# A change to a kernel

A Trainium2 kernel in Tile for eight cores. Each change is traced through the code before it is run; then its result is given, and at the end why.

## The inputs

From the reference program:

~~~python
kernel_name = 'mk_decoder_preln_d1_seqx_r8_2707fd'
~~~

The reference program's inputs, by name, type and shape, before any split over the cores:

~~~text
x: bfloat16 [16, 128, 256]
fside_S2_0: bfloat16 [128]
ctx_2048: bfloat16 [16, 128, 256]
L0_attn_W_Q: bfloat16 [16, 256, 128]
L0_attn_b_Q: bfloat16 [16, 128]
L0_attn_W_K: bfloat16 [16, 256, 128]
L0_attn_b_K: bfloat16 [16, 128]
L0_attn_W_V: bfloat16 [16, 256, 128]
L0_attn_b_V: bfloat16 [16, 128]
L0_attn_W_O: bfloat16 [16, 128, 256]
L0_attn_b_O: bfloat16 [256]
L0_xattn_k: bfloat16 [16, 256]
L0_ffn_gate_w: bfloat16 [16, 256]
L0_ffn_expert_gate_up: bfloat16 [16, 352, 256]
L0_ffn_expert_down: bfloat16 [16, 256, 176]
L0_ffn_shared_gate_up: bfloat16 [1408, 256]
L0_ffn_shared_down: bfloat16 [256, 704]
L0_ffn_shared_gate_vec: bfloat16 [1, 256]
~~~

## The kernel

This version passes the check below.

~~~python
from contextlib import ExitStack
import ml_dtypes
import numpy as np
import concourse.bass as bass
from concourse import mybir
BF = mybir.dt.bfloat16
F32 = mybir.dt.float32
ACT = mybir.ActivationFunctionType
ALU = mybir.AluOpType
AX = mybir.AxisListType
BFN = ml_dtypes.bfloat16
AXES = ("core_a", "core_b", "hbm")
EPS = 1e-5
GROUP = [list(range(8))]
def input_shard_spec():
    return {
        "x": (AXES, None, None),
        "ctx_2048": (AXES, None, None),
        "L0_ffn_expert_gate_up": (AXES, None, None),
        "L0_ffn_shared_gate_up": (AXES, None),
    }
def _tables():
    f = np.arange(64)
    inv = 1.0 / 10000.0 ** (2 * f / 128.0)
    ang = np.outer(inv, np.arange(128))
    s0 = 128.0 ** -0.25
    cos, sin = np.tile(np.cos(ang) * s0, (2, 2)), np.tile(np.sin(ang) * s0, (2, 2))
    rope = np.concatenate([cos, sin, -sin, cos], 1)
    ident = np.eye(128)
    q = np.arange(128) % 64
    mask_a = np.where(np.arange(64)[None, :] <= q[:, None], 0.0, -1e30)
    mask_b = np.where(np.arange(128)[None, :] <= 64 + q[:, None], 0.0, -1e30)
    bd = np.kron(np.eye(16), np.ones((8, 8)))
    z = np.zeros((128, 184))
    for b in range(2):
        for j in range(8):
            z[b * 64 + j * 8:b * 64 + j * 8 + 8, 56 + b * 64 + j] = 1.0
    const = np.concatenate([ident, mask_a, mask_b, bd, z, rope], 1)
    ex = np.kron(np.eye(16), np.ones((1, 8)))
    return const.astype(BFN), ex.astype(BFN)
def kernel(tc, ins, outs):
    nc = tc.nc
    out = outs[0]
    x, ctxi, fside = ins["x"], ins["ctx_2048"], ins["fside_S2_0"]
    WQ, WK, WV, WO = (ins["L0_attn_W_" + s] for s in "QKVO")
    bQ, bK, bV, bO = (ins["L0_attn_b_" + s] for s in "QKVO")
    kx = ins["L0_xattn_k"]
    gw, egu, edn = ins["L0_ffn_gate_w"], ins["L0_ffn_expert_gate_up"], ins["L0_ffn_expert_down"]
    sgu, sdn, svec = ins["L0_ffn_shared_gate_up"], ins["L0_ffn_shared_down"], ins["L0_ffn_shared_gate_vec"]
    const_np, ex_np = _tables()
    const_d = nc.inline_tensor(const_np, name="const_tab")
    exp_d = nc.inline_tensor(ex_np, name="exp_tab")
    kpad_d = nc.dram_tensor("kpad_d", [16, 384], BF)
    sy, pe, ve, sc, gp = nc.sync, nc.tensor, nc.vector, nc.scalar, nc.gpsimd
    with ExitStack() as es:
        P1 = es.enter_context(tc.tile_pool(name="p1", bufs=1))
        W = es.enter_context(tc.tile_pool(name="work", bufs=2))
        PS = es.enter_context(tc.tile_pool(name="ps", bufs=2, space=bass.MemoryType.PSUM))
        xnat = P1.tile([128, 2, 256], BF, name="xnat")
        sy.dma_start(out=xnat[:], in_=x[:, :, :].rearrange("b q c -> q b c"))
        NC = const_np.shape[1]
        const = P1.tile([128, 632], BF, name="const")
        sc.dma_start(out=const[:], in_=const_d[:, 0:632])
        ident = const[:, 0:128]
        mask_a = const[:, 128:192]
        mask_b = const[:, 192:320]
        bd = const[:, 320:448]
        zsel = const[:, 448:632]
        brow2 = P1.tile([8, 2, 256], BF, name="brow2")
        for i, bsrc in enumerate((bQ, bK)):
            sc.dma_start(out=brow2[:, i, :], in_=bsrc[:, :].rearrange("(a b) d -> a (b d)", b=2))
        kf = P1.tile([16, 256], BF, name="kf")
        sc.dma_start(out=kf[:], in_=kx[:, :])
        ropet = P1.tile([128, 1024], BF, name="ropet")
        sc.dma_start(out=ropet[:], in_=const_d[:, 632:1656])
        rope = ropet[:].rearrange("p (e c t) -> p e c t", e=2, c=2)
        kz = P1.tile([16, 384], BF, name="kz")
        gp.memset(kz[:], 0.0)
        gp.tensor_copy(out=kz[:, 0:256], in_=kf[:, 255::-1])
        gp.dma_start(out=kpad_d[:, :], in_=kz[:])
        wqk = [P1.tile([128, 2, 2, 4, 128], BF, name=f"wqk{g}", tag=f"wqk{g}") for g in range(4)]
        wq, wk = [w[:, 0] for w in wqk], [w[:, 1] for w in wqk]
        wv = [P1.tile([128, 4, 2, 128], BF, name=f"wv{g}") for g in range(4)]
        w1r = P1.tile([88, 8, 256], BF, name="w1r", tag="w1r")
        s1r = P1.tile([88, 2, 256], BF, name="s1r")
        def ldqk(dst, src, g):
            for k in range(2):
                sy.dma_start(out=dst[g][:, k],
                             in_=src[g * 4:(g + 1) * 4].rearrange("n (p k) d -> k p n d", k=2)[k])
        def ldv(g):
            sy.dma_start(out=wv[g][:].rearrange("p n k d -> p n (k d)"),
                         in_=WV[g * 4:(g + 1) * 4].rearrange("n (p k) d -> p n (k d)", k=2))
        for h in range(2):
            for g in (2 * h, 2 * h + 1):
                ldqk(wq, WQ, g)
                ldqk(wk, WK, g)
            if h == 0:
                brow = P1.tile([16, 128], BF, name="brow")
                sy.dma_start(out=brow[:], in_=bV[:, :])
            if h == 1:
                sy.dma_start(out=w1r[:], in_=egu[:, :, :].rearrange("e r c -> (e r) c").rearrange("(a p) c -> p a c", p=88))
                sy.dma_start(out=s1r[:], in_=sgu[:, :].rearrange("(a p) c -> p a c", p=88))
            ldv(2 * h)
            ldv(2 * h + 1)
        cx = P1.tile([128, 2, 256], BF, name="cx")
        xres = P1.tile([128, 2, 256], BF, name="xres")
        for dst, src in ((cx, ctxi), (xres, x)):
            for b in range(2):
                sy.dma_start(out=dst[b * 64:(b + 1) * 64], in_=src[b].rearrange("(t q) c -> q t c", t=2))
        fs = P1.tile([128, 2], BF, name="fs")
        for b in range(2):
            sy.dma_start(out=fs[b * 64:(b + 1) * 64, :], in_=fside[:].rearrange("(t q) -> q t", t=2))
        wo = P1.tile([128, 16, 256], BF, name="wo")
        for h in range(2):
            sy.dma_start(out=wo[:, h * 8:(h + 1) * 8], in_=WO[h * 8:(h + 1) * 8].rearrange("n d m -> d n m"))
        bo_r = P1.tile([1, 256], BF, name="bo_r")
        sy.dma_start(out=bo_r[:], in_=bO[:].unsqueeze(0))
        tt = P1.tile([128, 16, 256], BF, name="tt")
        kb = kpad_d[:, :]
        x1r = P1.tile([128, 16, 256], BF, name="x1r")
        for h in range(2):
            sy.dma_start(out=tt[:, h * 8:(h + 1) * 8],
                         in_=bass.AP(tensor=kb.tensor, offset=kb.offset + h * 8 * 384, ap=[[1, 128], [384, 8], [1, 256]]))
        for b in range(2):
            for j in range(8):
                p0 = b * 64 + j * 8
                sy.dma_start(out=x1r[p0:p0 + 8, :, :], in_=ctxi[b].rearrange("(h i) l -> i h l", i=8))
        gr = P1.tile([17, 256], BF, name="gr")
        sy.dma_start(out=gr[0:16, :], in_=gw[:, :])
        sy.dma_start(out=gr[16:17, :], in_=svec[:, :])
        expm = P1.tile([16, 128], BF, name="expm")
        sy.dma_start(out=expm[:], in_=exp_d[:, :])
        w2r = [P1.tile([128, 16, 176], BF, name=f"w2r{hb}", tag=f"wqk{hb}") for hb in range(2)]
        for hb in range(2):
            sy.dma_start(out=w2r[hb][:], in_=edn[:, hb * 128:(hb + 1) * 128, :].rearrange("e p i -> p e i"))
        s2r = P1.tile([128, 2, 704], BF, name="s2r")
        sy.dma_start(out=s2r[:], in_=sdn[:, :].rearrange("(h p) i -> p h i", p=128))
        ones = P1.tile([1, 256], BF, name="ones")
        ve.memset(ones[:], 1.0)
        mhalf = P1.tile([128, 1], F32, name="mhalf")
        gp.memset(mhalf[:], -0.5)
        def layernorm(src, dst):
            st = W.tile([128, 6], F32, tag="lnst", name="lnst")
            mv = W.tile([128, 2], F32, tag="lnmv", name="lnmv")
            ve.bn_stats(out=st[:], in_=src)
            ve.bn_aggr(out=mv[:], in_=st[:])
            r2 = W.tile([128, 1], F32, tag="lnr2", name="lnr2")
            ve.tensor_scalar(out=mv[:, 1:2], in0=mv[:, 1:2], scalar1=EPS, scalar2=None, op0=ALU.add)
            gp.tensor_tensor(out=r2[:], in0=mv[:, 1:2], in1=mhalf[:], op=ALU.pow)
            ve.tensor_scalar(out=dst, in0=src, scalar1=mv[:, 0:1], scalar2=r2[:, 0:1],
                             op0=ALU.subtract, op1=ALU.mult)
        def mtile(shape, tag="m", dt=F32, bufs=None):
            return PS.tile(shape, dt, tag=tag, name="ps_" + tag, **({"bufs": bufs} if bufs else {}))
        bsb = P1.tile([128, 2, 2, 8], F32, name="bsb")
        ptb = mtile([128, 32], "tp", BF)
        for i in range(2):
            for eo in range(2):
                pe.transpose(ptb[:, (i * 2 + eo) * 8:(i * 2 + eo + 1) * 8], brow2[:, i, eo::2], ident[0:8, 0:8])
        ve.tensor_copy(out=bsb[:].rearrange("p a b c -> p (a b c)"), in_=ptb[:])
        xnT = P1.tile([128, 2, 2, 128], BF, name="xnT")
        for b in range(2):
            xn = W.tile([128, 256], BF, tag="xn")
            layernorm(xnat[:, b, :], xn[:])
            pt = mtile([128, 2, 128], "tp", BF)
            for k in range(2):
                pe.transpose(pt[:, k, :], xn[:, k::2], ident)
            ve.tensor_copy(out=xnT[:, :, b, :], in_=pt[:])
        qkr = P1.tile([128, 2, 8, 2, 256], BF, name="qkr")
        qr, kr = qkr[:, 0], qkr[:, 1]
        def proj_qk(pr):
            g, o = pr // 2, (pr % 2) * 2
            for i, wt in enumerate((wq, wk)):
                pq = mtile([128, 2, 256], "acc" if i else "m")
                for eo in range(2):
                    for k in range(2):
                        lw = wt[g][:, k].rearrange("p n d -> p (n d)")[:, o * 128 + eo:(o + 2) * 128:2]
                        pe.matmul(pq[:, eo, :], lhsT=lw, rhs=xnT[:, k].rearrange("p b q -> p (b q)"),
                                  start=(k == 0), stop=(k == 1))
                eo_s = W.tile([128, 2, 256], BF, tag="eo", bufs=3, name="eo")
                for eo in range(2):
                    sc.activation(out=eo_s[:, eo, :], in_=pq[:, eo, :], func=ACT.Identity,
                                  bias=bsb[:, i, eo, pr:pr + 1], scale=1.0)
                ab = W.tile([128, 2, 2, 256], BF, tag="ab", bufs=3, name="ab")
                ve.tensor_tensor(out=ab[:], in0=eo_s[:].unsqueeze(2).to_broadcast([128, 2, 2, 256]), in1=rope,
                                 op=ALU.mult)
                abf = ab[:].rearrange("p e c t -> p e (c t)")
                eng = gp if i == 1 else ve
                eng.tensor_tensor(out=qkr[:, i, pr].rearrange("p c t -> p (c t)"), in0=abf[:, 0], in1=abf[:, 1],
                                  op=ALU.add)
        vs = P1.tile([128, 2, 16, 128], BF, name="vs")
        def proj_v(g):
            for b in range(2):
                pv = mtile([128, 512], "acc" if b else "m")
                for k in range(2):
                    pe.matmul(pv[:], lhsT=xnT[:, k, b, :], rhs=wv[g][:, :, k, :], start=(k == 0), stop=(k == 1))
                (ve.tensor_copy if b else sc.copy)(out=vs[:, b, g * 4:(g + 1) * 4, :], in_=pv[:].rearrange("p (n d) -> p n d", n=4))
        mine_e = P1.tile([128, 4, 352], BF, name="mine_e")
        mine_s = P1.tile([128, 2, 176], BF, name="mine_s")
        w1e = P1.tile([128, 4, 8, 352], BF, name="w1e")
        w1s = P1.tile([128, 2, 1472], BF, name="w1s")
        def shard_w1():
            ve.memset(w1s[:, :, 1408:1472], 0.0)
            for k in range(2):
                pt = mtile([128, 880], "tp", BF)
                for e in range(2):
                    for gu in range(2):
                        for h in range(2):
                            c0 = gu * 352 + e * 176 + h * 88
                            pe.transpose(pt[:, c0:c0 + 88], w1r[:, e * 4 + gu * 2 + h, k * 128:(k + 1) * 128],
                                         ident[0:88, 0:88])
                for h in range(2):
                    pe.transpose(pt[:, 704 + h * 88:792 + h * 88], s1r[:, h, k * 128:(k + 1) * 128],
                                 ident[0:88, 0:88])
                ve.tensor_copy(out=mine_e[:, 2 * k:2 * k + 2, :], in_=pt[:, 0:704].rearrange("p (g f) -> p g f", g=2))
                ve.tensor_copy(out=mine_s[:, k, :], in_=pt[:, 704:880])
            w1s_v = w1s[:, :, 0:1408].rearrange("p k (r f) -> p k r f", r=8)
            with tc.collective(replica_groups=GROUP, shared_outs=[w1e[:], w1s[:]], sems=2) as cc:
                r0, r1 = cc.sems
                i0 = cc.remote_dma_broadcast_einops(w1e[:], mine_e[:], remote_sem=r0, repeat="R p a f -> S p a R f")
                i1 = cc.remote_dma_broadcast_einops(w1s_v, mine_s[:], remote_sem=r1, repeat="R p a f -> S p a R f")
                cc.wait_inc(r0, i0, acquire=[w1e[:]])
                cc.wait_inc(r1, i1, acquire=[w1s[:]])
        zT = P1.tile([128, 2, 16, 128], BF, name="zT")
        def attn_group(t, par, prs):
            nh = len(prs)
            L = 64 * (t + 1)
            ps = mtile([128, nh, L], "s")
            mask = mask_a if t == 0 else mask_b
            pe.matmul(ps[:], lhsT=ident, rhs=mask.unsqueeze(1).to_broadcast([128, nh, L]), start=True, stop=False,
                      skip_group_check=True)
            sl = slice(par * 64, par * 64 + 64)
            for u, pr in enumerate(prs):
                for b in range(2):
                    for c in range(2):
                        q0 = b * 128 + t * 64
                        pe.matmul(ps[b * 64:(b + 1) * 64, u, :], lhsT=qr[sl, pr, c, q0:q0 + 64],
                                  rhs=kr[sl, pr, c, b * 128:b * 128 + L], start=False, stop=(c == 1),
                                  skip_group_check=True)
            nm = W.tile([128, 4], F32, tag="nm", name="nm")
            ve.tensor_reduce(out=nm[:], in_=ps[:], axis=AX.X, op=ALU.max, negate=True)
            p_s = W.tile([128, nh, L], BF, tag="p_s", name="p_s", bufs=2)
            rsum = W.tile([128, 4], F32, tag="rsum", name="rsum")
            for u in range(nh):
                sc.activation(out=p_s[:, u, :], in_=ps[:, u, :], func=ACT.Exp, bias=nm[:, u:u + 1], scale=1.0,
                              accum_out=rsum[:, u:u + 1])
            rinv = W.tile([128, 4], F32, tag="rinv", name="rinv")
            ve.reciprocal(out=rinv[:], in_=rsum[:])
            pn = W.tile([128, nh, L], BF, tag="pn", name="pn")
            gp.tensor_tensor(out=pn[:], in0=p_s[:], in1=rinv[:].unsqueeze(2).to_broadcast([128, nh, L]), op=ALU.mult)
            yield
            ptp = mtile([L, nh, 128], "tp", BF)
            for u in range(nh):
                pe.transpose(ptp[:, u, :], pn[:, u, :], ident)
            pT = W.tile([128, 4, 128], BF, tag="pT", name="pT")
            ve.tensor_copy(out=pT[0:L], in_=ptp[:])
            pz = mtile([128, 4, 128], "m")
            for u in range(4):
                n = prs[u] * 2 + par
                for b in range(2):
                    bs = slice(b * 64, (b + 1) * 64)
                    pe.matmul(pz[:, u, bs], lhsT=vs[0:L, b, n, :], rhs=pT[0:L, u, bs], start=True, stop=True)
            n0 = prs[0] * 2 + par
            sc.copy(out=zT[:, t, n0:n0 + 7:2, :], in_=pz[:])
            yield
        skx = P1.tile([128, 2, 256], BF, name="skx")
        x2T = P1.tile([128, 2, 2, 128], BF, name="x2T")
        x2e = P1.tile([128, 2, 2, 128, 8], BF, name="x2e")
        def ctx_ops(t):
            if True:
                gp.tensor_scalar(out=skx[:, t, :], in0=cx[:, t, :], scalar1=fs[:, t:t + 1], scalar2=None, op0=ALU.mult)
                pt = mtile([128, 2, 128], "tp", BF)
                for mb in range(2):
                    pe.transpose(pt[:, mb, :], cx[:, t, mb * 128:(mb + 1) * 128], ident)
                for mb in range(2):
                    ve.tensor_copy(out=x2T[:, t, mb, :].rearrange("p (h b j) -> p b h j", h=8, b=2),
                                   in_=pt[:, mb].rearrange("p (b h j) -> p b h j", b=2, h=8))
                    gp.tensor_copy(out=x2e[:, t, mb], in_=x2T[:, t, mb, :].unsqueeze(2).to_broadcast([128, 128, 8]))
        bor = P1.tile([1, 256], BF, name="bor")
        bvT = P1.tile([128, 16], BF, name="bvT")
        def bor_ops():
            ptv = mtile([128, 16], "tp", BF)
            pe.transpose(ptv[:], brow[:], ident[0:16, 0:16])
            ve.tensor_copy(out=bvT[:], in_=ptv[:])
            pb = mtile([1, 256], "acc")
            for n in range(16):
                pe.matmul(pb[:], lhsT=bvT[:, n:n + 1], rhs=wo[:, n, :], start=(n == 0), stop=False)
            pe.matmul(pb[:], lhsT=ones[:, 0:1], rhs=bo_r[:], start=False, stop=True)
            ve.tensor_copy(out=bor[:], in_=pb[:])
        h1 = P1.tile([128, 2, 256], F32, name="h1")
        h2 = P1.tile([128, 2, 256], F32, name="h2")
        x3T = P1.tile([128, 2, 2, 128], BF, name="x3T")
        kv = P1.tile([128, 2, 16, 8, 8], BF, name="kv", tag="w1r")
        wmix = P1.tile([128, 2, 4, 128], BF, name="wmix")
        gT = P1.tile([128, 2, 17], BF, name="gT")
        vecb = P1.tile([128, 2, 128], BF, name="vecb")
        def gate_ops():
            pt = mtile([128, 2, 18], "tp", BF)
            for k in range(2):
                pe.transpose(pt[:, k, 0:17], gr[:, k * 128:(k + 1) * 128], ident[0:17, 0:17])
            ve.tensor_copy(out=gT[:], in_=pt[:, :, 0:17])
            ve.tensor_copy(out=vecb[:], in_=gT[:, :, 16:17].to_broadcast([128, 2, 128]))
        def hyena(t):
            po = mtile([128, 256], "acc")
            pe.matmul(po[:], lhsT=ones[:, 0:128], rhs=bor[:], start=True, stop=False)
            for n in range(16):
                pe.matmul(po[:], lhsT=zT[:, t, n, :], rhs=wo[:, n, :], start=False, stop=(n == 15))
            ve.tensor_tensor(out=h1[:, t, :], in0=po[:], in1=xres[:, t, :], op=ALU.add)
            v = W.tile([128, 256], BF, tag="v", name="v")
            layernorm(h1[:, t, :], v[:])
            yield
            pt = mtile([128, 2, 128], "tp", BF)
            for mb in range(2):
                pe.transpose(pt[:, mb, :], v[:, mb * 128:(mb + 1) * 128], ident)
            vT = W.tile([128, 2, 128], BF, tag="vT", name="vT")
            for mb in range(2):
                sc.copy(out=vT[:, mb, :].rearrange("p (h b i) -> p b h i", h=8, b=2),
                        in_=pt[:, mb].rearrange("p (b h i) -> p b h i", b=2, h=8))
                ve.tensor_tensor(
                    out=kv[:, mb], in0=x2e[:, t, mb].rearrange("p (a j) i -> p a j i", j=8),
                    in1=vT[:, mb, :].rearrange("p (a i) -> p a i", i=8).unsqueeze(2).to_broadcast([128, 16, 8, 8]),
                    op=ALU.mult)
            sx = W.tile([128, 256], BF, tag="sx", name="sx")
            gp.tensor_tensor(out=sx[:], in0=v[:], in1=skx[:, t, :], op=ALU.mult)
            pd = mtile([128, 256], "m")
            pe.matmul(pd[:], lhsT=bd, rhs=sx[:], start=True, stop=True)
            skc = W.tile([128, 256], BF, tag="skc", name="skc")
            ve.tensor_tensor(out=skc[:], in0=pd[:], in1=cx[:, t, :], op=ALU.mult)
            yield
            pacc = mtile([128, 256], "acc")
            kvv = kv[:].rearrange("p m (h b) j i -> p m h (b j i)", b=2)
            for hh in range(4):
                py = mtile([128, 2, 256], "m")
                for u in range(2):
                    h = hh * 2 + u
                    hg = t * 8 + h
                    pe.matmul(py[:, u, :], lhsT=kvv[:, 0, h, :], rhs=tt[:, hg, 255::-1], start=True, stop=False)
                    pe.matmul(py[:, u, 128:256], lhsT=kvv[:, 1, h, :], rhs=tt[:, hg, 255:127:-1], start=False,
                              stop=True)
                yx = W.tile([128, 2, 256], BF, tag="yx", name="yx")
                ve.tensor_tensor(out=yx[:], in0=py[:], in1=x1r[:, t * 8 + hh * 2:t * 8 + hh * 2 + 2, :], op=ALU.mult)
                for u in range(2):
                    h = hh * 2 + u
                    pe.matmul(pacc[:], lhsT=zsel[:, 56 - 8 * h:184 - 8 * h], rhs=yx[:, u, :], start=(h == 0),
                              stop=False)
                yield
            pe.matmul(pacc[:], lhsT=ident, rhs=skc[:], start=False, stop=True)
            ve.tensor_tensor(out=h2[:, t, :], in0=pacc[:], in1=h1[:, t, :], op=ALU.add)
            x3 = W.tile([128, 256], BF, tag="x3", name="x3")
            layernorm(h2[:, t, :], x3[:])
            pt = mtile([128, 2, 128], "tp", BF)
            for k in range(2):
                pe.transpose(pt[:, k, :], x3[:, k * 128:(k + 1) * 128], ident)
            ve.tensor_copy(out=x3T[:, t], in_=pt[:])
            yield
            pl = mtile([128, 16], "acc")
            for k in range(2):
                pe.matmul(pl[:], lhsT=x3T[:, t, k, :], rhs=gT[:, k, 0:16], start=(k == 0), stop=(k == 1))
            m8 = W.tile([128, 8], F32, tag="m8", name="m8")
            ve.max(out=m8[:], in_=pl[:])
            nh_ = W.tile([128, 1], F32, tag="nh", name="nh")
            ve.tensor_scalar(out=nh_[:], in0=m8[:, 0:1], scalar1=-0.5, scalar2=None, op0=ALU.mult)
            tx = W.tile([128, 16], F32, tag="tx", name="tx")
            sc.activation(out=tx[:], in_=pl[:], func=ACT.Tanh, bias=nh_[:, 0:1], scale=0.5)
            td = W.tile([128, 16], F32, tag="td", name="td")
            ve.tensor_scalar(out=td[:], in0=tx[:], scalar1=-1.0, scalar2=1.0, op0=ALU.mult, op1=ALU.add)
            ex = W.tile([128, 16], F32, tag="ex", name="ex")
            ve.reciprocal(out=td[:], in_=td[:])
            ve.scalar_tensor_tensor(out=ex[:], in0=tx[:], scalar=1.0, in1=td[:], op0=ALU.add, op1=ALU.mult)
            em = W.tile([128, 16], F32, tag="em", name="em")
            es_ = W.tile([128, 1], F32, tag="es", name="es")
            ve.scalar_tensor_tensor(out=em[:], in0=pl[:], scalar=m8[:, 3:4], in1=ex[:], op0=ALU.is_ge, op1=ALU.mult,
                                    accum_out=es_[:])
            cw = W.tile([128, 16], BF, tag="cw", name="cw")
            er = W.tile([128, 1], F32, tag="er", name="er")
            ve.reciprocal(out=er[:], in_=es_[:])
            ve.tensor_scalar(out=cw[:], in0=em[:], scalar1=er[:, 0:1], scalar2=None, op0=ALU.mult)
            ptc = mtile([16, 128], "tp", BF)
            pe.transpose(ptc[:], cw[:], ident)
            cwT = W.tile([16, 128], BF, tag="cwT", name="cwT")
            ve.tensor_copy(out=cwT[:], in_=ptc[:])
            pc = mtile([128, 2, 128], "acc")
            pe.matmul(pc[:, 0, :], lhsT=expm[:], rhs=cwT[:], start=True, stop=True)
            for k in range(2):
                pe.matmul(pc[:, 1, :], lhsT=vecb[:, k, :], rhs=x3T[:, t, k, :], start=(k == 0), stop=(k == 1))
            ve.tensor_copy(out=wmix[:, t, 0:2, :], in_=pc[:, 0:1, :].to_broadcast([128, 2, 128]))
            th = W.tile([128, 128], F32, tag="th", name="th")
            sc.activation(out=th[:], in_=pc[:, 1, :], func=ACT.Tanh, scale=0.5)
            ve.tensor_scalar(out=wmix[:, t, 2:4, :], in0=th[:].unsqueeze(1).to_broadcast([128, 2, 128]),
                             scalar1=0.5, scalar2=0.5, op0=ALU.mult, op1=ALU.add)
            yield
        w2T = P1.tile([128, 28, 256], BF, name="w2T", tag="w2T")
        def w2_ops():
            gp.memset(w2T[64:128, 27, :], 0.0)
            for j0 in range(0, 28, 2):
                pt = mtile([128, 2, 256], "tp", BF)
                for q in range(2):
                    j = j0 + q
                    for hb in range(2):
                        hs = slice(hb * 128, (hb + 1) * 128)
                        if j < 22:
                            src = w2r[hb][:].rearrange("p e (r j) -> p (e r) j", j=22)[:, :, j]
                            pe.transpose(pt[:, q, hs], src, ident)
                        elif j < 27:
                            pe.transpose(pt[:, q, hs], s2r[:, hb, (j - 22) * 128:(j - 21) * 128], ident)
                        else:
                            pe.transpose(pt[0:64, q, hs], s2r[:, hb, 640:704], ident)
                cp = sc.copy
                if j0 < 26:
                    cp(out=w2T[:, j0:j0 + 2, :], in_=pt[:])
                else:
                    cp(out=w2T[:, j0, :], in_=pt[:, 0, :])
                    cp(out=w2T[0:64, j0 + 1, :], in_=pt[0:64, 1, :])
                if j0 % 4 == 2:
                    yield
        def ffn(t):
            py2 = mtile([128, 256], "acc")
            yield
            for j0 in range(0, 28, 4):
                pgt = mtile([128, 4, 128], "m")
                put = mtile([128, 4, 128], "s")
                for gu, dstp in enumerate((pgt, put)):
                    for q in range(4):
                        j = j0 + q
                        for k in range(2):
                            if j < 22:
                                lw = w1e[:, 2 * k + gu].rearrange("p r f -> p (r f)")[:, j::22]
                            else:
                                c0 = gu * 704 + (j - 22) * 128
                                lw = w1s[:, k, c0:c0 + 128]
                            pe.matmul(dstp[:, q, :], lhsT=lw, rhs=x3T[:, t, k, :], start=(k == 0), stop=(k == 1))
                sg = W.tile([128, 4, 128], BF, tag="sg", name="sg")
                sc.activation(out=sg[:], in_=pgt[:], func=ACT.Silu)
                s2 = W.tile([128, 4, 128], BF, tag="s2", name="s2")
                if j0 < 20:
                    wb = wmix[:, t, 0:1, :].to_broadcast([128, 4, 128])
                elif j0 == 20:
                    wb = wmix[:, t]
                else:
                    wb = wmix[:, t, 2:3, :].to_broadcast([128, 4, 128])
                ve.tensor_tensor(out=s2[:], in0=sg[:], in1=wb, op=ALU.mult)
                hT = W.tile([128, 4, 128], BF, tag="hT", name="hT", bufs=3)
                ve.tensor_tensor(out=hT[:], in0=put[:], in1=s2[:], op=ALU.mult)
                for q in range(4):
                    j = j0 + q
                    pe.matmul(py2[:], lhsT=hT[:, q, :], rhs=w2T[:, j, :], start=(j == 0), stop=(j == 27))
                yield
            mine = P1.tile([128, 256], BF, name=f"mine{t}")
            every = P1.tile([128, 8, 256], BF, name=f"every{t}", tag=f"wqk{2 + t}")
            ve.tensor_tensor(out=mine[:], in0=py2[:], in1=h2[:, t, :], op=ALU.add)
            with tc.collective(replica_groups=GROUP, shared_outs=[every[:]], sems=1) as cc:
                (recv,) = cc.sems
                inc = cc.remote_dma_broadcast_einops(every[:], mine[:], remote_sem=recv, repeat="R p f -> S p R f")
                cc.wait_inc(recv, inc, acquire=[every[:]])
            for b in range(2):
                dst = out[:, t * 64:(t + 1) * 64, :].rearrange("(r b) q f -> b q r f", b=2)[b]
                sy.dma_start(out=dst, in_=every[b * 64:(b + 1) * 64, :, :])
            yield
        def step(g, n=1):
            for _ in range(n):
                next(g, None)
        at = {(t, i): attn_group(t, i % 2, [0, 1, 2, 3] if i < 2 else [4, 5, 6, 7]) for t in range(2) for i in range(4)}
        for pr in range(4):
            proj_qk(pr)
        proj_v(0)
        proj_qk(4)
        proj_v(1)
        step(at[0, 0])
        proj_qk(5)
        step(at[0, 1])
        step(at[0, 0])
        proj_qk(6)
        step(at[0, 1])
        proj_qk(7)
        proj_v(2)
        step(at[0, 2])
        shard_w1()
        step(at[0, 3])
        proj_v(3)
        ctx_ops(0)
        step(at[0, 2])
        step(at[0, 3])
        bor_ops()
        step(at[1, 0])
        h0, h1_, w2, f0, f1 = hyena(0), hyena(1), w2_ops(), ffn(0), ffn(1)
        step(h0)
        step(at[1, 1])
        step(at[1, 0])
        step(h0)
        ctx_ops(1)
        step(at[1, 2])
        step(at[1, 1])
        step(h0, 2)
        step(at[1, 3])
        step(at[1, 2])
        step(h0, 2)
        step(at[1, 3])
        gate_ops()
        step(h1_)
        step(h0)
        step(w2)
        step(h0)
        step(w2, 2)
        step(h1_)
        step(f0, 2)
        step(w2)
        for _ in range(8):
            step(h1_)
            step(f0)
            step(w2)
        step(w2, 9)
        step(f0, 9)
        step(h1_, 9)
        step(f1, 20)
~~~

## The check

Each version is built for the chip and then run in the instruction-level simulator with its race detector on. The run must end, and the outputs must be finite and agree with the reference within bounds. A version can fail by a data race, a semaphore race, a deadlock, NaN or inf, wrong values, a read of memory that it has not written, or a refusal by the build. The simulator fills memory that was never written with NaN and refuses most reads of bytes that still belong to an earlier tile. Tile gives a tile its slot at its first write; tiles of one tag take their slots in the order in which the code first writes them, while other ready work may be reordered; a deadlock over slots is found when the kernel is built.

## Change 1, to the kernel above

~~~diff
--- before.py
+++ after.py
@@ -18,6 +18,8 @@
         "ctx_2048": (AXES, None, None),
         "L0_ffn_expert_gate_up": (AXES, None, None),
         "L0_ffn_shared_gate_up": (AXES, None),
+        "L0_ffn_expert_down": (None, AXES, None),
+        "L0_ffn_shared_down": (AXES, None),
     }
 def _tables():
     f = np.arange(64)
@@ -98,6 +100,10 @@
                 brow = P1.tile([16, 128], BF, name="brow")
                 sy.dma_start(out=brow[:], in_=bV[:, :])
             if h == 1:
+                w2sh = P1.tile([32, 3520], BF, name="w2sh", tag="x1r")
+                sy.dma_start(out=w2sh[:, 0:2816].rearrange("p (e i) -> p e i", e=16),
+                             in_=edn[:, :, :].rearrange("e p i -> p e i"))
+                sy.dma_start(out=w2sh[:, 2816:3520], in_=sdn[:, :])
                 sy.dma_start(out=w1r[:], in_=egu[:, :, :].rearrange("e r c -> (e r) c").rearrange("(a p) c -> p a c", p=88))
                 sy.dma_start(out=s1r[:], in_=sgu[:, :].rearrange("(a p) c -> p a c", p=88))
             ldv(2 * h)
@@ -117,7 +123,7 @@
         sy.dma_start(out=bo_r[:], in_=bO[:].unsqueeze(0))
         tt = P1.tile([128, 16, 256], BF, name="tt")
         kb = kpad_d[:, :]
-        x1r = P1.tile([128, 16, 256], BF, name="x1r")
+        x1r = P1.tile([128, 16, 256], BF, name="x1r", tag="x1r")
         for h in range(2):
             sy.dma_start(out=tt[:, h * 8:(h + 1) * 8],
                          in_=bass.AP(tensor=kb.tensor, offset=kb.offset + h * 8 * 384, ap=[[1, 128], [384, 8], [1, 256]]))
@@ -130,11 +136,6 @@
         sy.dma_start(out=gr[16:17, :], in_=svec[:, :])
         expm = P1.tile([16, 128], BF, name="expm")
         sy.dma_start(out=expm[:], in_=exp_d[:, :])
-        w2r = [P1.tile([128, 16, 176], BF, name=f"w2r{hb}", tag=f"wqk{hb}") for hb in range(2)]
-        for hb in range(2):
-            sy.dma_start(out=w2r[hb][:], in_=edn[:, hb * 128:(hb + 1) * 128, :].rearrange("e p i -> p e i"))
-        s2r = P1.tile([128, 2, 704], BF, name="s2r")
-        sy.dma_start(out=s2r[:], in_=sdn[:, :].rearrange("(h p) i -> p h i", p=128))
         ones = P1.tile([1, 256], BF, name="ones")
         ve.memset(ones[:], 1.0)
         mhalf = P1.tile([128, 1], F32, name="mhalf")
@@ -149,10 +150,10 @@
             gp.tensor_tensor(out=r2[:], in0=mv[:, 1:2], in1=mhalf[:], op=ALU.pow)
             ve.tensor_scalar(out=dst, in0=src, scalar1=mv[:, 0:1], scalar2=r2[:, 0:1],
                              op0=ALU.subtract, op1=ALU.mult)
-        def mtile(shape, tag="m", dt=F32, bufs=None):
-            return PS.tile(shape, dt, tag=tag, name="ps_" + tag, **({"bufs": bufs} if bufs else {}))
+        def mtile(shape, tag="m", dt=F32):
+            return PS.tile(shape, dt, tag=tag, name="ps_" + tag, bufs=1 if tag in ("tpa", "tph") else 2)
         bsb = P1.tile([128, 2, 2, 8], F32, name="bsb")
-        ptb = mtile([128, 32], "tp", BF)
+        ptb = mtile([128, 32], "tph", BF)
         for i in range(2):
             for eo in range(2):
                 pe.transpose(ptb[:, (i * 2 + eo) * 8:(i * 2 + eo + 1) * 8], brow2[:, i, eo::2], ident[0:8, 0:8])
@@ -161,7 +162,7 @@
         for b in range(2):
             xn = W.tile([128, 256], BF, tag="xn")
             layernorm(xnat[:, b, :], xn[:])
-            pt = mtile([128, 2, 128], "tp", BF)
+            pt = mtile([128, 2, 128], "tph", BF)
             for k in range(2):
                 pe.transpose(pt[:, k, :], xn[:, k::2], ident)
             ve.tensor_copy(out=xnT[:, :, b, :], in_=pt[:])
@@ -198,10 +199,13 @@
         mine_s = P1.tile([128, 2, 176], BF, name="mine_s")
         w1e = P1.tile([128, 4, 8, 352], BF, name="w1e")
         w1s = P1.tile([128, 2, 1472], BF, name="w1s")
-        def shard_w1():
+        mine_d = P1.tile([128, 28, 32], BF, name="mine_d")
+        w2T = P1.tile([128, 8, 28, 32], BF, name="w2T")
+        def shard_w():
+            gp.memset(mine_d[64:128, 27, :], 0.0)
             ve.memset(w1s[:, :, 1408:1472], 0.0)
             for k in range(2):
-                pt = mtile([128, 880], "tp", BF)
+                pt = mtile([128, 880], "tpa", BF)
                 for e in range(2):
                     for gu in range(2):
                         for h in range(2):
@@ -213,13 +217,22 @@
                                  ident[0:88, 0:88])
                 ve.tensor_copy(out=mine_e[:, 2 * k:2 * k + 2, :], in_=pt[:, 0:704].rearrange("p (g f) -> p g f", g=2))
                 ve.tensor_copy(out=mine_s[:, k, :], in_=pt[:, 704:880])
+            pt = mtile([128, 28, 32], "tpa", BF)
+            for j in range(28):
+                n = 64 if j == 27 else 128
+                src = w2sh[:, j:2816:22] if j < 22 else w2sh[:, 2816 + (j - 22) * 128:2816 + (j - 22) * 128 + n]
+                pe.transpose(pt[0:n, j, :], src, ident[0:32, 0:32])
+            ve.tensor_copy(out=mine_d[:, 0:27, :], in_=pt[:, 0:27, :])
+            ve.tensor_copy(out=mine_d[0:64, 27, :], in_=pt[0:64, 27, :])
             w1s_v = w1s[:, :, 0:1408].rearrange("p k (r f) -> p k r f", r=8)
-            with tc.collective(replica_groups=GROUP, shared_outs=[w1e[:], w1s[:]], sems=2) as cc:
-                r0, r1 = cc.sems
+            with tc.collective(replica_groups=GROUP, shared_outs=[w1e[:], w1s[:], w2T[:]], sems=3) as cc:
+                r0, r1, r2 = cc.sems
                 i0 = cc.remote_dma_broadcast_einops(w1e[:], mine_e[:], remote_sem=r0, repeat="R p a f -> S p a R f")
                 i1 = cc.remote_dma_broadcast_einops(w1s_v, mine_s[:], remote_sem=r1, repeat="R p a f -> S p a R f")
+                i2 = cc.remote_dma_broadcast_einops(w2T[:], mine_d[:], remote_sem=r2, repeat="R p a f -> S p R a f")
                 cc.wait_inc(r0, i0, acquire=[w1e[:]])
                 cc.wait_inc(r1, i1, acquire=[w1s[:]])
+                cc.wait_inc(r2, i2, acquire=[w2T[:]])
         zT = P1.tile([128, 2, 16, 128], BF, name="zT")
         def attn_group(t, par, prs):
             nh = len(prs)
@@ -248,12 +261,12 @@
             pn = W.tile([128, nh, L], BF, tag="pn", name="pn")
             gp.tensor_tensor(out=pn[:], in0=p_s[:], in1=rinv[:].unsqueeze(2).to_broadcast([128, nh, L]), op=ALU.mult)
             yield
-            ptp = mtile([L, nh, 128], "tp", BF)
+            ptp = mtile([L, nh, 128], "tpa", BF)
             for u in range(nh):
                 pe.transpose(ptp[:, u, :], pn[:, u, :], ident)
             pT = W.tile([128, 4, 128], BF, tag="pT", name="pT")
             ve.tensor_copy(out=pT[0:L], in_=ptp[:])
-            pz = mtile([128, 4, 128], "m")
+            pz = mtile([128, 4, 128], "s" if t else "m")
             for u in range(4):
                 n = prs[u] * 2 + par
                 for b in range(2):
@@ -268,7 +281,7 @@
         def ctx_ops(t):
             if True:
                 gp.tensor_scalar(out=skx[:, t, :], in0=cx[:, t, :], scalar1=fs[:, t:t + 1], scalar2=None, op0=ALU.mult)
-                pt = mtile([128, 2, 128], "tp", BF)
+                pt = mtile([128, 2, 128], "tph", BF)
                 for mb in range(2):
                     pe.transpose(pt[:, mb, :], cx[:, t, mb * 128:(mb + 1) * 128], ident)
                 for mb in range(2):
@@ -278,7 +291,7 @@
         bor = P1.tile([1, 256], BF, name="bor")
         bvT = P1.tile([128, 16], BF, name="bvT")
         def bor_ops():
-            ptv = mtile([128, 16], "tp", BF)
+            ptv = mtile([128, 16], "tph", BF)
             pe.transpose(ptv[:], brow[:], ident[0:16, 0:16])
             ve.tensor_copy(out=bvT[:], in_=ptv[:])
             pb = mtile([1, 256], "acc")
@@ -294,21 +307,22 @@
         gT = P1.tile([128, 2, 17], BF, name="gT")
         vecb = P1.tile([128, 2, 128], BF, name="vecb")
         def gate_ops():
-            pt = mtile([128, 2, 18], "tp", BF)
+            pt = mtile([128, 2, 18], "tph", BF)
             for k in range(2):
                 pe.transpose(pt[:, k, 0:17], gr[:, k * 128:(k + 1) * 128], ident[0:17, 0:17])
             ve.tensor_copy(out=gT[:], in_=pt[:, :, 0:17])
             ve.tensor_copy(out=vecb[:], in_=gT[:, :, 16:17].to_broadcast([128, 2, 128]))
         def hyena(t):
             po = mtile([128, 256], "acc")
-            pe.matmul(po[:], lhsT=ones[:, 0:128], rhs=bor[:], start=True, stop=False)
-            for n in range(16):
-                pe.matmul(po[:], lhsT=zT[:, t, n, :], rhs=wo[:, n, :], start=False, stop=(n == 15))
+            for i in range(16):
+                n = (i // 8) * 8 + (i % 4) * 2 + (i // 4) % 2
+                pe.matmul(po[:], lhsT=zT[:, t, n, :], rhs=wo[:, n, :], start=(i == 0), stop=False)
+            pe.matmul(po[:], lhsT=ones[:, 0:128], rhs=bor[:], start=False, stop=True)
             ve.tensor_tensor(out=h1[:, t, :], in0=po[:], in1=xres[:, t, :], op=ALU.add)
             v = W.tile([128, 256], BF, tag="v", name="v")
             layernorm(h1[:, t, :], v[:])
             yield
-            pt = mtile([128, 2, 128], "tp", BF)
+            pt = mtile([128, 2, 128], "tph", BF)
             for mb in range(2):
                 pe.transpose(pt[:, mb, :], v[:, mb * 128:(mb + 1) * 128], ident)
             vT = W.tile([128, 2, 128], BF, tag="vT", name="vT")
@@ -321,7 +335,7 @@
                     op=ALU.mult)
             sx = W.tile([128, 256], BF, tag="sx", name="sx")
             gp.tensor_tensor(out=sx[:], in0=v[:], in1=skx[:, t, :], op=ALU.mult)
-            pd = mtile([128, 256], "m")
+            pd = mtile([128, 256], "tpa" if t else "m")
             pe.matmul(pd[:], lhsT=bd, rhs=sx[:], start=True, stop=True)
             skc = W.tile([128, 256], BF, tag="skc", name="skc")
             ve.tensor_tensor(out=skc[:], in0=pd[:], in1=cx[:, t, :], op=ALU.mult)
@@ -329,7 +343,7 @@
             pacc = mtile([128, 256], "acc")
             kvv = kv[:].rearrange("p m (h b) j i -> p m h (b j i)", b=2)
             for hh in range(4):
-                py = mtile([128, 2, 256], "m")
+                py = mtile([128, 2, 256], ("acc" if hh % 2 else "tpa") if t else "m")
                 for u in range(2):
                     h = hh * 2 + u
                     hg = t * 8 + h
@@ -347,7 +361,7 @@
             ve.tensor_tensor(out=h2[:, t, :], in0=pacc[:], in1=h1[:, t, :], op=ALU.add)
             x3 = W.tile([128, 256], BF, tag="x3", name="x3")
             layernorm(h2[:, t, :], x3[:])
-            pt = mtile([128, 2, 128], "tp", BF)
+            pt = mtile([128, 2, 128], "tph", BF)
             for k in range(2):
                 pe.transpose(pt[:, k, :], x3[:, k * 128:(k + 1) * 128], ident)
             ve.tensor_copy(out=x3T[:, t], in_=pt[:])
@@ -374,7 +388,7 @@
             er = W.tile([128, 1], F32, tag="er", name="er")
             ve.reciprocal(out=er[:], in_=es_[:])
             ve.tensor_scalar(out=cw[:], in0=em[:], scalar1=er[:, 0:1], scalar2=None, op0=ALU.mult)
-            ptc = mtile([16, 128], "tp", BF)
+            ptc = mtile([16, 128], "tph", BF)
             pe.transpose(ptc[:], cw[:], ident)
             cwT = W.tile([16, 128], BF, tag="cwT", name="cwT")
             ve.tensor_copy(out=cwT[:], in_=ptc[:])
@@ -388,30 +402,6 @@
             ve.tensor_scalar(out=wmix[:, t, 2:4, :], in0=th[:].unsqueeze(1).to_broadcast([128, 2, 128]),
                              scalar1=0.5, scalar2=0.5, op0=ALU.mult, op1=ALU.add)
             yield
-        w2T = P1.tile([128, 28, 256], BF, name="w2T", tag="w2T")
-        def w2_ops():
-            gp.memset(w2T[64:128, 27, :], 0.0)
-            for j0 in range(0, 28, 2):
-                pt = mtile([128, 2, 256], "tp", BF)
-                for q in range(2):
-                    j = j0 + q
-                    for hb in range(2):
-                        hs = slice(hb * 128, (hb + 1) * 128)
-                        if j < 22:
-                            src = w2r[hb][:].rearrange("p e (r j) -> p (e r) j", j=22)[:, :, j]
-                            pe.transpose(pt[:, q, hs], src, ident)
-                        elif j < 27:
-                            pe.transpose(pt[:, q, hs], s2r[:, hb, (j - 22) * 128:(j - 21) * 128], ident)
-                        else:
-                            pe.transpose(pt[0:64, q, hs], s2r[:, hb, 640:704], ident)
-                cp = sc.copy
-                if j0 < 26:
-                    cp(out=w2T[:, j0:j0 + 2, :], in_=pt[:])
-                else:
-                    cp(out=w2T[:, j0, :], in_=pt[:, 0, :])
-                    cp(out=w2T[0:64, j0 + 1, :], in_=pt[0:64, 1, :])
-                if j0 % 4 == 2:
-                    yield
         def ffn(t):
             py2 = mtile([128, 256], "acc")
             yield
@@ -430,19 +420,19 @@
                             pe.matmul(dstp[:, q, :], lhsT=lw, rhs=x3T[:, t, k, :], start=(k == 0), stop=(k == 1))
                 sg = W.tile([128, 4, 128], BF, tag="sg", name="sg")
                 sc.activation(out=sg[:], in_=pgt[:], func=ACT.Silu)
-                s2 = W.tile([128, 4, 128], BF, tag="s2", name="s2")
+                s2 = W.tile([128, 4, 128], BF, tag="s2", name="s2", bufs=3)
+                ve.tensor_tensor(out=s2[:], in0=put[:], in1=sg[:], op=ALU.mult)
                 if j0 < 20:
                     wb = wmix[:, t, 0:1, :].to_broadcast([128, 4, 128])
                 elif j0 == 20:
                     wb = wmix[:, t]
                 else:
                     wb = wmix[:, t, 2:3, :].to_broadcast([128, 4, 128])
-                ve.tensor_tensor(out=s2[:], in0=sg[:], in1=wb, op=ALU.mult)
-                hT = W.tile([128, 4, 128], BF, tag="hT", name="hT", bufs=3)
-                ve.tensor_tensor(out=hT[:], in0=put[:], in1=s2[:], op=ALU.mult)
+                hT = W.tile([128, 4, 128], BF, tag="hT", name="hT", bufs=4)
+                ve.tensor_tensor(out=hT[:], in0=s2[:], in1=wb, op=ALU.mult)
                 for q in range(4):
                     j = j0 + q
-                    pe.matmul(py2[:], lhsT=hT[:, q, :], rhs=w2T[:, j, :], start=(j == 0), stop=(j == 27))
+                    pe.matmul(py2[:], lhsT=hT[:, q, :], rhs=w2T[:, :, j, :], start=(j == 0), stop=(j == 27))
                 yield
             mine = P1.tile([128, 256], BF, name=f"mine{t}")
             every = P1.tile([128, 8, 256], BF, name=f"every{t}", tag=f"wqk{2 + t}")
@@ -459,55 +449,44 @@
             for _ in range(n):
                 next(g, None)
         at = {(t, i): attn_group(t, i % 2, [0, 1, 2, 3] if i < 2 else [4, 5, 6, 7]) for t in range(2) for i in range(4)}
+        h0, h1_, f0, f1 = hyena(0), hyena(1), ffn(0), ffn(1)
         for pr in range(4):
             proj_qk(pr)
+        proj_qk(4)
         proj_v(0)
-        proj_qk(4)
+        proj_qk(5)
         proj_v(1)
+        proj_qk(6)
         step(at[0, 0])
-        proj_qk(5)
+        proj_qk(7)
         step(at[0, 1])
+        proj_v(2)
+        proj_v(3)
+        step(at[0, 2])
         step(at[0, 0])
-        proj_qk(6)
+        step(at[0, 3])
         step(at[0, 1])
-        proj_qk(7)
-        proj_v(2)
-        step(at[0, 2])
-        shard_w1()
-        step(at[0, 3])
-        proj_v(3)
         ctx_ops(0)
+        shard_w()
         step(at[0, 2])
         step(at[0, 3])
         bor_ops()
         step(at[1, 0])
-        h0, h1_, w2, f0, f1 = hyena(0), hyena(1), w2_ops(), ffn(0), ffn(1)
-        step(h0)
         step(at[1, 1])
+        step(h0, 3)
         step(at[1, 0])
-        step(h0)
-        ctx_ops(1)
         step(at[1, 2])
         step(at[1, 1])
-        step(h0, 2)
+        step(h0, 4)
         step(at[1, 3])
         step(at[1, 2])
-        step(h0, 2)
+        step(h0, 1)
         step(at[1, 3])
+        ctx_ops(1)
         gate_ops()
-        step(h1_)
-        step(h0)
-        step(w2)
-        step(h0)
-        step(w2, 2)
-        step(h1_)
-        step(f0, 2)
-        step(w2)
-        for _ in range(8):
-            step(h1_)
-            step(f0)
-            step(w2)
-        step(w2, 9)
+        step(h0, 9)
+        step(h1_, 7)
+        step(f0, 4)
+        step(h1_, 9)
         step(f0, 9)
-        step(h1_, 9)
         step(f1, 20)
~~~

### Trace

1. Hunks in order.
- Input spec: shards `L0_ffn_expert_down` on its middle axis and `L0_ffn_shared_down` on rows.
- Loads: new `w2sh` [32, 3520] under tag "x1r", filled by two sync DMAs. `x1r` takes the same tag. `w2r` and `s2r` are removed.
- `mtile`: tags "tpa" and "tph" with one buffer each, two for the others. "tp" is gone.
- `shard_w`: new `mine_d` and a reshaped `w2T` [128, 8, 28, 32], 28 transposes, and a third broadcast with semaphore r2.
- Attention: `ptp` moves to "tpa", and `pz` to "s" when t is 1.
- `hyena`: the bias matmul goes last with permuted head order. `pd` and `py` move to "tpa"/"acc" when t is 1.
- `w2_ops` is removed. In `ffn` the two products are reordered, `s2` gets 3 buffers, `hT` gets 4, and rhs becomes `w2T[:, :, j, :]`.
- Schedule: the order of many calls changes, among them `step` calls, `proj_qk` and `proj_v` calls, the shard call, `ctx_ops(1)` and `gate_ops()`.

2. Shards. With 8 ranks, each holds 256/8 = 32 rows of both down matrices. `edn` is then [16, 32, 176], and `"e p i -> p e i"` gives [32, 16, 176], which is 2816 columns. `sdn` is [32, 704], filling 2816:3520. Both match `w2sh`.

3. Is the tag shared by `w2sh` and `x1r` a cycle? `w2sh` is first written ahead of `x1r` in code order. The `x1r` DMAs wait for the readers of `w2sh`, which are the transposes in `shard_w`. Those need `w2sh`, `w1r`, `s1r` and `const`, all loaded ahead of `x1r`. In the code only `gr`, `expm` and the output stores follow `x1r` on sync, none of which `shard_w` or the projections need. There is no cycle. Bytes: 7040 against 8192, so the slot size does not grow.

4. PSUM banks: m 2 + acc 2 + s 2 + tpa 1 + tph 1 = 8 of 8. Largest new tiles: [128, 28, 32] bf16 is 1792 B, [128, 880] bf16 is 1760 B, and `py` [128, 2, 256] fp32 is 2048 B. Each fits one 2 KiB bank.

5. Transposes into `mine_d`. At j = 0, `w2sh[:, 0:2816:22]` has 128 columns, and column index e*176 + r*22 + j gives row (e, r), the order of the old `(e r)`. At j = 21 it starts at 21 and has 128 columns. At j = 26, 2816 + 512 to 3456. At j = 27, n = 64 and it runs 3456:3520, into partitions 0 to 63. The copies cover j 0 to 26 on all partitions and j 27 on 0:64, and the memset covers 64:128. Every byte of `mine_d` is written before the broadcast. GpSimd's memset touches SBUF only.

6. Broadcast. `"R p a f -> S p R a f"` gives [128, 8, 28, 32], the shape of `w2T`. r2 has its own wait with `acquire=[w2T[:]]`. As rhs, `w2T[:, :, j, :]` is [128, 8, 32], 256 columns in the order r*32 + f, which is the original hidden order. That closes.

7. `ffn` algebra: put·sg·wb in either order. The first op has one PSUM input (`put`) and one SBUF input, and the second has two SBUF inputs. Both are legal for VectorE. SBUF growth: `mine_d` 1792 + 1024 + 1024, less 2816 for `s2r`, and tags wqk0/1 shrink from 5632 to 4096 each. The total falls.

8. `hyena` accumulation: i = 0 has start, and the `ones` matmul has stop. The head map gives i = 0..3 → 0, 2, 4, 6; i = 4..7 → 1, 3, 5, 7; i = 8 → 8; i = 15 → 15. All 16 heads occur once. The t = 0 heads come from the second steps of at[0, 0..3], all made before the first `step(h0, 3)`.

9. Are slots in "acc" exhausted for t = 1? `pacc` holds one bank and `py` for hh = 1 and 3 takes the other, released by `yx`. `step(h1_, 7)` finishes `pacc` before `f0` first writes `py2`. After that `py2` holds one bank while `pl` and `pc` use the other in turn. No stall. On "s", `ps` is read out by the max and the exps before `pz` needs a bank. That drains as well.

10. The schedule now, counting yields in `hyena`. Yield 1 follows the layernorm to `v`. Yield 2 follows `skc`. Yields 3 to 6 end the four trips of `hh`. Yield 7 follows the `x3T` copy. Yield 8 ends the gate part, which begins at `pl = mtile([128, 16], "acc")`. The eighth `next` therefore runs the gate.

11. Calls on h0 in the new order: `step(h0, 3)` reaches yield 3 (hh = 0), `step(h0, 4)` reaches yield 7 (hh = 1, 2, 3, then `x3T`), and `step(h0, 1)` reaches yield 8. After that come `step(at[1, 3])`, `ctx_ops(1)` and `gate_ops()`. So does the gate part of t = 0 come before `gate_ops()`? In the old order h0 had 1 + 1 + 2 + 2 = 6 steps, then `gate_ops()`, then steps 7 and 8. In the new order 3 + 4 + 1 = 8 steps precede it.

12. What does step 8 read? `pe.matmul(pl[:], lhsT=x3T[:, t, k, :], rhs=gT[:, k, 0:16], ...)` and `lhsT=vecb[:, k, :]`. The only writers are in `gate_ops`: `ve.tensor_copy(out=gT[:], in_=pt[:, :, 0:17])` and `ve.tensor_copy(out=vecb[:], ...)`. Neither tile has an earlier write anywhere in the file, and both are fresh tiles with their own tags. Dependencies follow the traced order, so the matmul has no producer to wait for. The later copies are ordered after it as write-after-read at best. Reordering cannot put the write first.

13. Recheck that the order is not saved by exhausted or skipped steps: `step` calls `next` n times, nothing else advances h0, and `step(h0, 9)` after `gate_ops()` then finds only the end of the generator. For h1_, all steps come after `gate_ops()`, so t = 1 is sound. `skx` and `x2e` for t = 1 come from `ctx_ops(1)`, also ahead of h1_. `expm` is loaded by DMA at the top, so `expm` in step 8 is sound.

14. Weighing. The read of `gT` (then `vecb`) ahead of its only write is certain on every schedule. Since a tile receives its slot at its first write, the fault could show as the builder refusing a read of a tile with no slot, but its nature remains a read of unwritten memory. NaN would be the consequence only if the read were let through. Everything else traced closes. The forecast is a failure by reading never-written memory.

Verdict before the run: it reads memory that it has not written, or goes out of bounds (chance of passing: 4 in 100).

### Result

The version read memory that it had not written, or went out of bounds.

~~~text
concourse.bass_interp.WorkerFailure: Worker process crashed during simulation: 3 (exit code 1), 5 (exit code 1), 7 (exit code 1)
Worker 3 raised RuntimeError: Attempt to read data for sbuf tensor gT_251 (id: 64) accessed memory that's uninitialized
(The other workers' errors are in this exception's `raised`, and on stderr.)
~~~

## Trying a fix

Step 12 found this fault: the message's sbuf tensor `gT_251`, reported by worker 3, is the `gT` that h0's eighth step reads before `gate_ops()` writes it. A repair must put `gate_ops()` ahead of `step(h0, 1)`, which mends `vecb` too and keeps the new schedule.

~~~diff
--- before.py
+++ after.py
@@ -481,8 +481,8 @@
         step(at[1, 3])
         step(at[1, 2])
+        gate_ops()
         step(h0, 1)
         step(at[1, 3])
         ctx_ops(1)
-        gate_ops()
         step(h0, 9)
         step(h1_, 7)
~~~

The copies into `gT` and `vecb` now precede every read of them. `gate_ops()` needs only `gr`, `ident` and a "tph" bank, which the copies of `x3T` release; no bank or byte is added. In the code the DMA of `gr` stands behind `x1r`, whose slot `shard_w` frees earlier. What remains is a fault hidden behind the first, in the third broadcast or the moved PSUM tags; the count of banks and writes speaks against one. Chance of passing: 91 in 100.

The patched version passed the check.

The pass confirms that with `gate_ops()` ahead of the eighth step of `h0` the version holds in the simulator; it was not run on a chip. The patch cures the fault and gives up no part of the change. The cause's "must put `gate_ops()` ahead of `step(h0, 1)`" is too strong: dropping `step(h0, 1)` would also order the write first, since `step(h0, 9)` follows `gate_ops()`, but would undo part of the new schedule.

## Why change 1 failed

Tile takes dependencies from the order in which the code issues instructions, so a read issued before its tile's first write has no producer to wait for. Before the change, `h0` had made six steps when `gate_ops()` was called, and its gate part is the eighth.

A run on a chip would meet the fault too: the code puts no write before the matmul, so it would multiply by whatever SBUF holds there, and the gate weights would be wrong unless those bytes happened to be right (not run).

The trace in hindsight. Steps 10 to 12 decided it, and they hold: eight yields, eight steps, one late writer.

The byte count of step 7 holds. `wqk` is 2·2·4·128·2 = 4096 B and `w2r` was 16·176·2 = 5632 B, so the tags wqk0 and wqk1 give back 1536 B each. `mine_d` and the extra buffers of `s2` and `hT` add 1792 + 1024 + 1024 B, `s2r` gives back 2816 B, and `w2sh` adds nothing because it shares the larger slot of `x1r`. The net is 2048 B less.

The result settles the open doubt in step 14: the build allowed the read, and the simulator refused it. The pass of the patched version agrees, in the simulator, with what steps 2 to 9 closed, though it tested none of those hunks alone.

To carry over. When a change reorders calls that advance generators, count the yields up to each read of a tile filled by a separate helper, and check that the helper's call comes before the step that emits that read.
